# A change to a kernel

A Trainium2 kernel in raw Bass. Each change is traced through the code before it is run; then its result is given, and at the end why.

## The inputs

From the reference program:

~~~python
kernel_name = 'mk_adaln_d1_jaxref_r8_4af303'
_drawn_inputs = setup_inputs
def setup_inputs(seed: int=0):
    np.random.seed(seed)
    _w = jnp.asarray
    def _L0_attn_setup():
        import jax, jax.numpy as jnp
        import numpy as np
        D = 128
        H = 16
        HD = D // H
        EPS = 1e-06
        def _rmsnorm(x, w):
            xf = x.astype(jnp.float32)
            var = jnp.mean(xf * xf, axis=-1, keepdims=True)
            return (w * (xf * jax.lax.rsqrt(var + EPS))).astype(x.dtype)
        key = jax.random.key(seed)
        ks = jax.random.split(key, 10)
        B, N = (2, 256)
        s = 0.02
        return {'x': jax.random.normal(ks[0], (B, N, D), jnp.float32), 'Wq': jax.random.normal(ks[1], (D, D + H), jnp.float32) * s, 'bq': jnp.zeros((D + H,), jnp.float32), 'Wk': jax.random.normal(ks[2], (D, D), jnp.float32) * s, 'bk': jnp.zeros((D,), jnp.float32), 'Wv': jax.random.normal(ks[3], (D, D), jnp.float32) * s, 'bv': jnp.zeros((D,), jnp.float32), 'Wo': jax.random.normal(ks[4], (D, D), jnp.float32) * s, 'bo': jnp.zeros((D,), jnp.float32), 'qn_w': jnp.ones((HD,), jnp.float32), 'kn_w': jnp.ones((HD,), jnp.float32)}
    _L0_attn_in = _L0_attn_setup()
    def _L0_ffn_setup():
        import jax, jax.numpy as jnp
        import numpy as np
        TOP_K = 2
        key = jax.random.key(seed)
        k1, k2, k3 = jax.random.split(key, 3)
        B, S, H, E, D = (4, 128, 128, 32, 128)
        x = jax.random.normal(k1, (B, S, H), dtype=jnp.float32)
        router_w = jax.random.normal(k2, (E, H), dtype=jnp.float32) * (1.0 / np.sqrt(H))
        bound = float(np.sqrt(6.0 / ((1.0 + 0.01 ** 2) * H)))
        expert_weights = jax.random.uniform(k3, (E, H, D), dtype=jnp.float32, minval=-bound, maxval=bound)
        return {'x': x, 'router_w': router_w, 'expert_weights': expert_weights}
    _L0_ffn_in = _L0_ffn_setup()
    _L0_c = _w((lambda *s: np.random.randn(*s).astype(np.float32) * 0.05)(32, 128))
    _L0_wmod = _w((lambda *s: np.random.randn(*s).astype(np.float32) * 0.05)(128, 6 * 128) * 128 ** (-0.5))
    _d = {'L0_attn_x': _L0_attn_in['x'], 'L0_attn_Wq': _L0_attn_in['Wq'], 'L0_attn_bq': _L0_attn_in['bq'], 'L0_attn_Wk': _L0_attn_in['Wk'], 'L0_attn_bk': _L0_attn_in['bk'], 'L0_attn_Wv': _L0_attn_in['Wv'], 'L0_attn_bv': _L0_attn_in['bv'], 'L0_attn_Wo': _L0_attn_in['Wo'], 'L0_attn_bo': _L0_attn_in['bo'], 'L0_attn_qn_w': _L0_attn_in['qn_w'], 'L0_attn_kn_w': _L0_attn_in['kn_w'], 'L0_ffn_router_w': _L0_ffn_in['router_w'], 'L0_ffn_expert_weights': _L0_ffn_in['expert_weights'], 'L0_c': _L0_c, 'L0_wmod': _L0_wmod}
    _x0 = _d['L0_attn_x']
    _d['L0_attn_x'] = jax.random.normal(jax.random.fold_in(jax.random.key(seed), 1), (32, 256, 128), dtype=_x0.dtype)
    del _x0
    return _d
def setup_inputs(seed=0):
    import zlib
    import numpy as np
    out = dict(_drawn_inputs(seed))
    spreads = {'L0_attn_bq': (0.0, 0.8),
     'L0_attn_bk': (0.0, 2.0),
     'L0_attn_bv': (0.0, 0.8),
     'L0_attn_bo': (0.0, 0.3),
     'L0_attn_qn_w': (1.0, 0.6),
     'L0_attn_kn_w': (1.0, 0.6)}
    factors = {'L0_attn_Wq': 8.0, 'L0_attn_Wk': 8.0, 'L0_attn_Wv': 8.0, 'L0_attn_Wo': 8.0}
    for name, (base, spread) in spreads.items():
        noise = np.random.default_rng([zlib.crc32(name.encode()), seed]).standard_normal(out[name].shape)
        drawn = base * np.exp(spread * noise) if base else spread * noise
        out[name] = jnp.asarray(drawn.astype(out[name].dtype))
    for name, factor in factors.items():
        out[name] = (out[name] * factor).astype(out[name].dtype)
    return out
~~~

## The kernel

This version passes the check below. Parts that the changes do not touch are left out, as marked.

~~~python
import numpy as np
import concourse.bass as bass
import concourse.mybir as mybir
F32 = mybir.dt.float32
BF16 = mybir.dt.bfloat16
I32 = mybir.dt.int32
U32 = mybir.dt.uint32
ALU = mybir.AluOpType
ACT = mybir.ActivationFunctionType
AX = mybir.AxisListType
P = 128
NB, NT = 32, 256
TB = NT // P
H, HD = 16, 8
E, TOPK = 32, 2
# ... lines 16 to 24 left out
MAX_UNITS = (TOPK * TOK + E * (UR - 1)) // UR
# ... lines 26 to 29 left out
LEAST = TOPK * TOK // UR
# ... lines 31 to 44 left out
def build(nc, x, Wq, bq, Wk, bk, Wv, bv, Wo, bo, qn_w, kn_w, router_w, expert_w, c_in, wmod, out):
    from contextlib import ExitStack
    ctx = ExitStack()
    def sb(name, shape, dt=F32):
        return ctx.enter_context(nc.sbuf_tensor(name, shape, dt))
# ... lines 50 to 55 left out
    with ctx:
# ... lines 57 to 117 left out
        qn = sb("qn", [P, TB, 2 * P])
        parts = sb("parts", [P, 2, 3, NT], BF16)
        rest = sb("rest", [P, 2, NT])
        q_aug = [sb(f"q_aug{i}", [P, H, NT], BF16) for i in range(2)]
        k_aug = [sb(f"k_aug{i}", [P, H, NT], BF16) for i in range(2)]
        negmax = sb("negmax", [P, TB, H])
        msplit = sb("msplit", [P, TB, 2, H])
        mlead = sb("mlead", [P, TB, H], BF16)
        mrows = sb("mrows", [2 * H, NT], BF16)
        v_aug = [sb(f"v_aug{i}", [P, TB, H, VW]) for i in range(2)]
        eg = sb("eg", [P, 2, TB, H])
        pr = sb("pr", [P, PR, TB, NT])
        oT = sb("oT", [P, GROUPS, NT])
        den = sb("den", [P, TB, H])
        fac = sb("fac", [P, TB, H])
        on = sb("on", [P, TB, P])
        onT = sb("onT", [P, NT])
        x_o = sb("x_o", [P, 2, TB, P])
        mod_o = sb("mod_o", [P, 2, 4, P])
        xga = sb("xga", [P, TB, P])
        x1 = sb("x1", [P, 2, TB, P])
        xh2 = sb("xh2", [P, TB, P])
        h2a = sb("h2a", [P, TB, P])
        h2 = sb("h2", [P, 2, TB, P])
        h2T = sb("h2T", [P, NT])
        lg = sb("lg", [P, TB, E])
        top = sb("top", [P, TB, 8])
        topi = sb("topi", [P, TB, 8], U32)
        dlg = sb("dlg", [P, TB, E + TOPK])
        elg = sb("elg", [P, TB, E + TOPK])
        esum = sb("esum", [P, TB])
        rsum = sb("rsum", [P, TB])
        oh = sb("oh", [P, TOPK, TB, E])
        mask = sb("mask", [P, TB, E], BF16)
        carry = sb("carry", [P, E])
        rk = sb("rk", [P, TB, E])
        ohr = sb("ohr", [P, TOPK, TB, E])
        slot = sb("slot", [P, 2, TOPK * TB], U32)
        slot_all = sb("slot_all", [P, NB * TOPK * TB])
        idx_all = sb("idx_all", [P, NB * TOPK * TB])
        p_all = sb("p_all", [P, NB * TOPK * TB])
        ucount = sb("ucount", [P, E], I32)
        nunit = sb("nunit", [P, E])
        uend = sb("uend", [P, E])
        ubeg = sb("ubeg", [P, E])
        ufirst = sb("ufirst", [P, E])
        uge = sb("uge", [P, E])
        uin = sb("uin", [P, E])
        usel = sb("usel", [P, 2, E])
        ucol = sb("ucol", [P, 2])
        table = sb("table", [P, 2 * P], I32)
        xs_sb = [sb(f"xs{i}", [P, TG, P]) for i in range(XB)]
        xsT = [sb(f"xsT{i}", [P, TG * P]) for i in range(XB)]
        ys_sb = [sb(f"ys{i}", [P, TG, P]) for i in range(2)]
        NPAIR = NB * TOPK * TB
        CH = 32
        ohd = sb("ohd", [P, CH, E])
        ohd2 = sb("ohd2", [P, CH, E])
        dsl = sb("dsl", [P, NPAIR])
        gidx_f = sb("gidx_f", [P, NPAIR])
        gidx = sb("gidx", [P, NPAIR], I32)
        gi = sb("gi", [P, 2, TOPK * TB], U32)
# ... lines 180 to 186 stand in the diff
        st_ps = [ps(f"st_ps{i}", [P, TB, NT]) for i in range(3)]
        mx_ps = [ps(f"mx_ps{i}", [P, TB, NT]) for i in range(2)]
        o_ps = ps("o_ps", [P, 512])
        misc = [ps(f"misc{i}", [P, 512]) for i in range(2)]
        in_bank = [t[:].rearrange("p a b -> p (a b)") for t in st_ps] + [o_ps[:]]
        out_bank = [t[:].rearrange("p a b -> p (a b)") for t in mx_ps] + [t[:] for t in misc]
        loads, w_ld = sem("loads"), sem("w_ld")
        c_ld, wm_ld = sem("c_ld"), sem("wm_ld")
        aug_z, ones_ld = sem("aug_z"), sem("ones_ld")
        we_ld = sem("we_ld")
        perm = sem("perm")
        gp_const = sem("gp_const")
        dve_const = sem("dve_const")
        s_exp = sem("s_exp")
        s_e1 = sem("s_e1")
        s_sc = sem("s_sc")
        cT_ps, cT_done, mod_ps, mod_sb, rwT_ps, rwT_done, saT_ps, saT_d, caT_d, bias_ps, bias_sb, bias_st = (
            sem(n) for n in ("cT_ps", "cT_done", "mod_ps", "mod_sb", "rwT_ps", "rwT_done", "saT_ps", "saT_d", "caT_d", "bias_ps",
                             "bias_sb", "bias_st"))
        clamp = sem("clamp")
        mod_st = sem("mod_st")
        xp_ld = [sem(f"xp_ld{i}") for i in range(2)]
        bp_ld = [sem(f"bp_ld{i}") for i in range(2)]
        xo_ld = [sem(f"xo_ld{i}") for i in range(2)]
        st_d, mv_d, lnv_d, y_d, n1_d, n1b_d, rstd_d, shift_d, xh1_d, wqb_d = (
            sem(n) for n in ("st_d", "mv_d", "lnv_d", "y_d", "n1_d", "n1b_d", "rstd_d", "shift_d", "xh1_d", "wqb_d"))
        hT_ps, hT_d, qkv_ps, qkv_d = (sem(n) for n in ("hT_ps", "hT_d", "qkv_ps", "qkv_d"))
        sq_d, ss_d, lnm_d, r0_d, n2_d, n2b_d, rr_d, qn_d = (
            sem(n) for n in ("sq_d", "ss_d", "lnm_d", "r0_d", "n2_d", "n2b_d", "rr_d", "qn_d"))
        qkT_ps, hi_d, rest_d, mid_d, lo_d = (sem(n) for n in ("qkT_ps", "hi_d", "rest_d", "mid_d", "lo_d"))
        parts_st = sem("parts_st")
        aug_ld = [[sem(f"aug_ld{i}{j}") for j in range(2)] for i in range(2)]
        mps_r, mx_d = sem("mps_r"), sem("mx_d")
        mlead_d, mwide_d, msplit_d, mT_ps, mrows_d = (sem(n) for n in ("mlead_d", "mwide_d", "msplit_d", "mT_ps", "mrows_d"))
        mrow_ld = sem("mrow_ld")
        v_d, eg_d = sem("v_d"), sem("eg_d")
        st_r, exp_d = sem("st_r"), sem("exp_d")
        pv_d, oT_d = sem("pv_d"), sem("oT_d")
        o2_ps, den_d, fac_d, on_d = sem("o2_ps"), sem("den_d"), sem("fac_d"), sem("on_d")
        onT_ps, onT_d, wo_ps, xga_d, wob_d, x1_done = (
            sem(n) for n in ("onT_ps", "onT_d", "wo_ps", "xga_d", "wob_d", "x1_done"))
        x1_st = [sem(f"x1_st{i}") for i in range(2)]
        xh2_d, h2a_d, h2_d = (sem(n) for n in ("xh2_d", "h2a_d", "h2_d"))
        h2T_ps, h2T_d, lg_ps, lg_d, top_d, topi_d, dlg_d, elg_d, esum_d, rsum_d, p_d, idxa_d, oh_d, mask_d = (
            sem(n) for n in ("h2T_ps", "h2T_d", "lg_ps", "lg_d", "top_d", "topi_d", "dlg_d", "elg_d", "esum_d",
                             "rsum_d", "p_d", "idxa_d", "oh_d", "mask_d"))
        rank_ps, rk_d, carry_d, ohr_d, slot_d, slota_d = (
            sem(n) for n in ("rank_ps", "rk_d", "carry_d", "ohr_d", "slot_d", "slota_d"))
        scat = [sem(f"scat{i}") for i in range(2)]
        tab = sem("tab")
        tab_ps, table_d, lead_st = (sem(n) for n in ("tab_ps", "table_d", "lead_st"))
        xs_ld = [sem(f"xs_ld{i}") for i in range(XB)]
        xsT_ps, xsT_d, ye_ps, ye_d = sem("xsT_ps"), sem("xsT_d"), sem("ye_ps"), sem("ye_d")
        ys_st = [sem(f"ys_st{i}") for i in range(2)]
        look = sem("look")
        gidx_d, gi_d = sem("gidx_d"), sem("gi_d")
        yg_ld = [sem(f"yg_ld{i}") for i in range(2)]
        f_ld = [sem(f"f_ld{i}") for i in range(2)]
        yw_d, yc_d, yb_d, of_d = sem("yw_d"), sem("yc_d"), sem("yb_d"), sem("of_d")
        out_st = [sem(f"out_st{i}") for i in range(2)]
        def score_bank(b, h):
            return (h + b.par) % 3
        def score_bank_read(b, h):
            return -2 if b.par or h > 1 else -1
        def wait(eng, s, n):
            if isinstance(n, int) and n <= 0:
                return
            eng.wait_ge(s, n)
# ... lines 255 to 303 left out
        def group_rows(engine, n, lo, most):
            start = n * (UG * XB) + lo
            cols = table[0:1, start:start + UG * XB] if isinstance(start, int) else table[0:1, bass.ds(start, UG * XB)]
            return nc.values_load_multi_w_load_instructions(cols, engines=[engine], min_val=0, max_val=most,
                                                            skip_runtime_bounds_check_because="the table holds rows and columns of whole units only")[1]
        def load_group(eng, rows, i):
            for k in range(UG):
                eng.dma_start(xs_sb[i][:, k * TB:(k + 1) * TB, :],
                              xs_d[bass.ds(rows[i * UG + k], UR), :].rearrange("(p k) f -> p k f", k=TB)).then_inc(xs_ld[i], 16)
        def rows_complete(eng):
            for i in range(2):
                eng.wait_ge(scat[i], 16 * TOPK * TB * NB // 2)
# ... lines 316 to 319 left out
        def _(sp):
# ... lines 321 to 328 left out
            def load_x(dst, s, b):
                sp.dma_start(dst, x[b].rearrange("(p t) f -> p t f", t=TB) if isinstance(b, int)
                             else x[bass.ds(b, 1)].rearrange("o (p t) f -> (o p) t f", t=TB)).then_inc(s, 16)
            def mod_rows(dst, s, b, lo, n):
                row = mod_d[b, lo * P:(lo + n) * P] if isinstance(b, int) else \
                    mod_d[bass.ds(b, 1), lo * P:(lo + n) * P].rearrange("o f -> (o f)")
# ... lines 335 to 340 left out
            def load_bias(b):
# ... lines 342 to 344 left out
                row = bias_d[b.n] if isinstance(b.n, int) else bias_d[bass.ds(b.n, 1)].rearrange("o f -> (o f)")
# ... lines 346 to 354 left out
            def store_x1(b):
                wait(sp, x1_done, b.n + 1)
                dst = x1_d[b.n] if isinstance(b.n, int) else x1_d[bass.ds(b.n, 1)].rearrange("o t f -> (o t) f")
                sp.dma_start(dst.rearrange("(p t) f -> p t f", t=TB), x1[:, b.par]).then_inc(x1_st[b.par], 16)
            @of_batch
            def store_parts(b):
# ... lines 361 to 366 left out
                for a, n in enumerate(TERMS):
                    sp.dma_start(q_d[b.par, row:row + n].rearrange("a p t -> p a t"),
                                 parts[:, 0, a:a + 1, :].broadcast_to([P, n, NT])).then_inc(parts_st, 16)
# ... lines 370 to 416 left out
            def final_loads(b, nth, par):
                wait(sp, of_d, b - 1)
                src = x1_d[b] if isinstance(b, int) else x1_d[bass.ds(b, 1)].rearrange("o t f -> (o t) f")
                sp.dma_start(x1_f[:, par], src.rearrange("(p t) f -> p t f", t=TB)).then_inc(f_ld[par], 16)
                mod_rows(gb_f[:, par], f_ld[par], b, GB, 1)
            def final_store(b, par):
                wait(sp, of_d, b + 1)
                dst = out[b] if isinstance(b, int) else out[bass.ds(b, 1)].rearrange("o t f -> (o t) f")
# ... lines 425 to 436 left out
        def _(gp):
# ... lines 438 to 444 left out
            for dst, pattern, mult in (
                (iota_e, [[1, E]], 0), (iota_p, [[1, 1]], 1), (iota_c, [[P, E]], 0), (pad_row, [[1, 1]], REGION), (past_pad, [[1, 1]], UR - REGION), (unit0, [[REGION // UR, E]], 0), (carry, [[REGION, E]], 0),
            ):
                base = {"pad_row": -LEAST * REGION, "past_pad": LEAST * REGION, "unit0": 1, "carry": UR}.get(dst.name, 0)
                nc.gpsimd.iota(dst[:], pattern=pattern, base=base, channel_multiplier=mult,
# ... lines 450 to 466 left out
            def scale_wqkv(b):
# ... lines 468 to 472 left out
                nc.gpsimd.tensor_tensor(wq_b[:, b.par], wqkv[:], caT[:, bass.ds(b.n, 1)].broadcast_to([P, QKVG]),
                                        ALU.mult).then_inc(wqb_d, 1)
# ... lines 475 to 478 left out
            def norm_qk(b, t):
# ... lines 480 to 482 left out
                nc.gpsimd.tensor_tensor(
                    qn[:, t].rearrange("p (k d h) -> p k d h", k=2, h=H),
                    qkvg[:, b.par, t, 0:2 * P].rearrange("p (k d h) -> p k d h", k=2, h=H),
                    rr[:, t * 2 * H:(t + 1) * 2 * H].rearrange("p (k h) -> p k h", h=H).unsqueeze(2).broadcast_to(
                        [P, 2, HD, H]), ALU.mult).then_inc(qn_d, 1)
# ... lines 488 to 510 left out
            def x_plus_bias(b):
# ... lines 512 to 514 left out
                nc.gpsimd.tensor_tensor(xga[:], x_o[:, b.par], mod_o[:, b.par, 1:2, :].broadcast_to([P, TB, P]),
                                        ALU.add).then_inc(xga_d, 1)
            @of_batch
            def scale_wo(b):
# ... lines 519 to 521 left out
                nc.gpsimd.tensor_tensor(wo_b[:, b.par], wo[:], mod_o[:, b.par, 0, :], ALU.mult).then_inc(wob_d, 1)
            @of_batch
            def scale_ln2(b):
# ... lines 525 to 527 left out
                nc.gpsimd.tensor_tensor(h2a[:], xh2[:], mod_o[:, b.par, 3:4, :].broadcast_to([P, TB, P]),
                                        ALU.mult).then_inc(h2a_d, 1)
            @of_batch
            def shift_ln2(b):
# ... lines 532 to 534 left out
                nc.gpsimd.tensor_tensor(h2[:, b.par], h2a[:], mod_o[:, b.par, 2:3, :].broadcast_to([P, TB, P]),
                                        ALU.add).then_inc(h2_d, 1)
            @of_batch
            def less_largest(b):
# ... lines 539 to 541 left out
                nc.gpsimd.tensor_tensor(dlg[:, :, 0:E], lg[:], top[:, :, 0:1].broadcast_to([P, TB, E]), ALU.subtract).then_inc(dlg_d, 1)
                nc.gpsimd.tensor_tensor(dlg[:, :, E:E + TOPK], top[:, :, 0:TOPK], top[:, :, 0:1].broadcast_to([P, TB, TOPK]),
                                ALU.subtract).then_inc(dlg_d, 1)
            @of_batch
            def chosen(b):
# ... lines 547 to 549 left out
                nc.gpsimd.tensor_tensor(mask[:], oh[:, 0], oh[:, 1], ALU.add).then_inc(mask_d, 1)
            @of_batch
            def chosen_ranks(b):
                wait(gp, rk_d, b.n + 1)
                wait(gp, oh_d, b.n + 1)
                wait(gp, slot_d, b.n)
                gp.nop(nofuse=True)
                nc.gpsimd.tensor_tensor(ohr[:].rearrange("p j t e -> p j (t e)"), oh[:].rearrange("p j t e -> p j (t e)"),
                                rk[:].rearrange("p t e -> p (t e)").unsqueeze(1).broadcast_to([P, TOPK, TB * E]),
                                ALU.mult).then_inc(ohr_d, 1)
            @of_batch
            def keep_index(b):
                wait(gp, topi_d, b.n + 1)
                gp.nop(nofuse=True)
                nc.gpsimd.tensor_copy(idx_all[:, bass.ts(b.n, TOPK * TB)].rearrange("p (j t) -> p j t", t=TB),
                                      topi[:, :, 0:TOPK].rearrange("p t j -> p j t")).then_inc(idxa_d, 1)
            @of_batch
            def keep_weights(b):
                wait(gp, rsum_d, b.n + 1)
                gp.nop(nofuse=True)
                nc.gpsimd.tensor_tensor(p_all[:, bass.ts(b.n, TOPK * TB)].rearrange("p (j t) -> p j t", t=TB),
                                        elg[:, :, E:E + TOPK].rearrange("p t j -> p j t"),
                                        rsum[:].unsqueeze(1).broadcast_to([P, TOPK, TB]), ALU.mult).then_inc(p_d, 1)
            @of_batch
            def keep_slot(b):
                wait(gp, slot_d, b.n + 1)
                gp.nop(nofuse=True)
                nc.gpsimd.tensor_copy(slot_all[:, bass.ts(b.n, TOPK * TB)], slot[:, b.par]).then_inc(slota_d, 1)
            @of_batch
            def scatter(b, k):
                wait(gp, slot_d, b.n + 1)
                gp.nop(nofuse=True)
                nc.gpsimd.indirect_dma_start(xs_d, bass.IndirectOffsetOnAxis(ap=slot[:, b.par, k:k + 1], axis=0),
                                             h2[:, b.par, k % TB, :], None).then_inc(scat[b.par], 16)
            def step(ahead, b0, b1, b2, b3, b4, b5, b6, b7, b8):
                if b7 is not None and not (isinstance(b7.n, int) and b7.n == NB - 1):
                    scatter(b7, 3)
                copy_v(b2)
                x_plus_bias(b4)
                scale_wo(b4)
                low_part(b1)
                keep_slot(b7)
                scale_wqkv(b0)
                chosen(b6)
                scale_ln2(b5)
                keep_index(b6)
                chosen_ranks(b6)
                shift_ln2(b5)
                max_lead(b2)
                max_lead_wide(b2)
                max_rest(b2)
                scatter(b6, 0)
                scatter(b6, 1)
                keep_weights(b8)
                scatter(b6, 2)
                if b6 is not None and isinstance(b6.n, int) and b6.n == NB - 1:
                    scatter(b6, 3)
                less_largest(b6)
                norm_qk(b0, 0)
                norm_qk(b0, 1)
            run(gp, step)
            for i in range(2):
                gp.wait_ge(ys_st[i], 16 * GROUPS_E // 2)
            def gathers(b, par):
                wait(gp, gi_d, b + 1)
                wait(gp, yc_d, TB * (b - 1))
                gp.nop(nofuse=True)
                for k in range(TOPK * TB):
                    nc.gpsimd.indirect_dma_start(
                        yg[:, par, k, :], None, ys_d,
                        bass.IndirectOffsetOnAxis(ap=gi[:, par, k:k + 1], axis=0)).then_inc(yg_ld[par], 16)
            gathers(0, 0)
            gathers(1, 1)
            with gp.Fori(1, NB // 2) as n:
                for par in range(2):
                    gathers(n * 2 + par, par)
        @block.scalar
        def _(act):
            act.preload_act_table_set("natural_log_exp_and_others")
            act.wait_ge(c_ld, 16)
            nc.scalar.activation(sc[:], c_sb[:], ACT.Exp, scale=-1.0).then_inc(s_exp, 1)
            for dst, src in (
                (wqkv[:, 2 * P:3 * P], Wv), (wqkv[:, 3 * P:QKVG], Wq[:, P:P + H]),
                (bqkv[:, 2 * P:3 * P], bv.partition_broadcast(NB)), (bqkv[:, 3 * P:QKVG], bq[P:P + H].partition_broadcast(NB)),
            ):
                act.dma_start(dst, src).then_inc(w_ld, 16)
            for dst, src in ((rw[:], router_w), (wo[:], Wo), (bo_b[:], bo.partition_broadcast(NB))):
                act.dma_start(dst, src).then_inc(loads, 16)
            for k, w in enumerate((qn_w, kn_w)):
                act.dma_start(w_col[:, k:k + 1], w.unsqueeze(1).unsqueeze(2).broadcast_to([HD, H, 1])).then_inc(loads, 16)
            act.wait_ge(cT_ps, 1)
            nc.scalar.activation(cT[:], misc[0][:, 0:NB], ACT.Copy).then_inc(cT_done, 1)
            act.wait_ge(dve_const, 2)
            def zero_leads(e, n):
                leads = xs_d.rearrange("(e r) f -> e r f", r=REGION)[e:e + n, 0:UR, :]
                act.dma_start(leads.rearrange("e (p k) f -> p e (k f)", p=P),
                              zeros[:].rearrange("p (e c) -> p e c", e=LEAD_EARLY)[:, 0:n, :]).then_inc(lead_st, 16)
            def log_var(n, src, scale, eps_col, ready, tmp, tmp_d):
                wait(act, ready, n + 1)
                nc.scalar.activation(tmp, src, ACT.Ln, bias=eps[:, eps_col:eps_col + 1], scale=scale).then_inc(tmp_d, 1)
            def rsqrt_seed(n, tmp, tmp_d, dst, dst_d):
                wait(act, tmp_d, n + 1)
                nc.scalar.activation(dst, tmp, ACT.Exp, scale=-0.5).then_inc(dst_d, 1)
            def normalise(src, lo, dst, dst_d):
                for t in range(TB):
                    ins = nc.scalar.activation(dst[:, t], src[:, t], ACT.Identity, scale=rstd[:, lo + t:lo + t + 1],
                                               bias=shift[:, lo + t:lo + t + 1])
                ins.then_inc(dst_d, 1)
            @of_norms
            def norms_log(k, part, ahead, b4):
                log_var(k, mv[:, part, 1], 1.0, 0, mv_d, lnv[:, part], lnv_d)
            @of_norms
            def norms_seed(k, part, ahead, b4):
                rsqrt_seed(k, lnv[:, part], lnv_d, y[:, part], y_d)
            @of_batch
            def ln1_normalise(b):
                wait(act, shift_d, b.n + 1)
                wait(act, hT_ps, b.n)
                normalise(x_p[:, b.par], 0, xh1, xh1_d)
            @of_batch
            def h1_transposed(b):
                wait(act, hT_ps, b.n + 1)
                wait(act, qkv_ps, TB * b.n)
                nc.scalar.activation(hT[:], misc[BANK["hT"]][:, 0:NT], ACT.Copy).then_inc(hT_d, 1)
            @of_batch
            def squares(b):
                wait(act, qkv_d, TB * (b.n + 1))
                wait(act, ss_d, b.n)
                nc.scalar.activation(sq[:], qkvg[:, b.par, :, 0:2 * P], ACT.Square).then_inc(sq_d, 1)
            @of_batch
            def rms_log(b):
# ... lines 681 to 702 left out
            def gate_exp(b):
                wait(act, qkv_d, TB * (b.n + 1))
                wait(act, den_d, TB * (b.n - 1))
# ... lines 706 to 807 left out
        def _(dve):
# ... lines 809 to 812 left out
            v.tensor_scalar(sgn[:], sc[:], 1.0, None, ALU.add).then_inc(s_e1, 1)
            dve.wait_ge(s_e1, 1)
            v.reciprocal(mag[:], sgn[:]).then_inc(s_e1, 1)
            dve.wait_ge(s_e1, 2)
            v.tensor_tensor(sc[:], c_sb[:], mag[:], ALU.mult).then_inc(s_sc, 1)
            def newton_a(n, y, half, y_d, t1, t1_d):
                wait(dve, y_d, n + 1)
                v.scalar_tensor_tensor(t1, y, half, y, ALU.mult, ALU.mult).then_inc(t1_d, 1)
            def newton_b(n, var, eps_v, t1, t1_d, t2, t2_d):
                wait(dve, t1_d, n + 1)
                v.scalar_tensor_tensor(t2, var, eps_v, t1, ALU.add, ALU.mult).then_inc(t2_d, 1)
            def newton_c(n, y, t2, t2_d, dst, dst_d):
                wait(dve, t2_d, n + 1)
                v.scalar_tensor_tensor(dst, t2, 1.5, y, ALU.add, ALU.mult).then_inc(dst_d, 1)
# ... lines 827 to 858 left out
            def norms_shift(k, part, ahead, b4):
                wait(dve, rstd_d, k + 1)
                v.scalar_tensor_tensor(shift[:, part], mv[:, part, 0], -1.0, rstd[:, part], ALU.mult, ALU.mult).then_inc(shift_d, 1)
# ... lines 862 to 875 left out
            v.tensor_tensor(bias[:], st_ps[0][0:NB].rearrange("p a b -> p (a b)")[:, 0:QKVG], bqkv[:], ALU.add).then_inc(bias_sb, 1)
            dve.wait_ge(mod_ps, 1)
            v.tensor_copy(mod[:, GA * P:GABO * P], o_ps[0:NB, 0:P]).then_inc(clamp, 1)
            v.tensor_copy(mod[:, SB * P:MODS * P], o_ps[0:NB, P:4 * P]).then_inc(clamp, 1)
            dve.wait_ge(clamp, 2)
            k = 2
            for col in (CB,):
                m = mod[:, col * P:(col + 1) * P]
                v.tensor_scalar(m, m, 1.0, None, ALU.add).then_inc(mod_sb, 1)
            for col in (GA, GB):
                m = mod[:, col * P:(col + 1) * P]
                for ins in (
                    lambda: v.tensor_scalar(sgn[:], m, 0.0, 2.0, ALU.is_ge, ALU.mult),
                    lambda: v.scalar_tensor_tensor(mag[:], m, -1.0, m, ALU.mult, ALU.max),
                    lambda: v.tensor_scalar(mag[:], mag[:], 0.25, None, ALU.max),
                    lambda: v.scalar_tensor_tensor(m, sgn[:], -1.0, mag[:], ALU.add, ALU.mult),
                ):
                    ins().then_inc(clamp, 1)
                    k += 1
                    dve.wait_ge(clamp, k)
            dve.wait_ge(loads, 16 * 5)
            v.tensor_tensor(mod[:, GABO * P:SB * P], mod[:, GA * P:GABO * P], bo_b[0:NB, :], ALU.mult).then_inc(mod_sb, 1)
            v.memset(zeros[:], 0.0).then_inc(dve_const, 1)
            @of_batch
            def qkv_out(b, t):
                wait(dve, v_d, b.n - 1)
                wait(dve, eg_d, b.n - 1)
                wait(dve, qn_d, TB * (b.n - 1))
                wait(dve, bp_ld[b.par], 16 * (b.nth + 1))
                wait(dve, qkv_ps, TB * b.n + t + 1)
                v.tensor_tensor(qkvg[:, b.par, t], misc[BANK[f"qkv{t}"]][:, 0:QKVG], bias_p[:, b.par], ALU.add).then_inc(qkv_d, 1)
            @of_batch
            def square_sums(b):
                wait(dve, sq_d, b.n + 1)
                v.tensor_reduce(ss[:].rearrange("p (k h) -> p k h", h=H),
                                sq[:].rearrange("p t (k d h) -> p (t k) h d", k=2, h=H), AX.X, ALU.add).then_inc(ss_d, 1)
            @of_batch
            def rms_newton_a(b):
                newton_a(b.n, r0[:], -0.5 / HD, r0_d, n2[:], n2_d)
            @of_batch
            def rms_newton_b(b):
                newton_b(b.n, ss[:], RMS_EPS * HD, n2[:], n2_d, n2b[:], n2b_d)
            @of_batch
            def rms_newton_c(b):
                wait(dve, qn_d, TB * b.n)
                newton_c(b.n, r0[:], n2b[:], n2b_d, rr[:], rr_d)
            @of_batch
            def rest_part(b):
                wait(dve, hi_d, 2 * (b.n + 1))
                wait(dve, lo_d, b.n)
                for k in range(2):
                    ins = v.scalar_tensor_tensor(rest[:, k], misc[BANK["qkT"]][:, k * NT:(k + 1) * NT], w_col[:, k:k + 1],
                                                 parts[:, k, 0], ALU.mult, ALU.subtract)
                ins.then_inc(rest_d, 1)
            @of_batch
            def max_head(b, h):
                wait(dve, mps_r, H * b.n + h + 1)
                if h == 0:
                    wait(dve, msplit_d, b.n)
                v.tensor_reduce(negmax[:, :, h], mx_ps[h % 2][:], AX.X, ALU.max, negate=True).then_inc(mx_d, 1)
            def heads_out(qc):
                return misc[BANK[f"o2{qc}"]][:].rearrange("p (h w) -> p h w", w=VW)
            @of_batch
            def denominator(b, qc):
                wait(dve, eg_d, b.n + 1)
                wait(dve, o2_ps, TB * b.n + qc + 1)
# ... lines 942 to 953 stand in the diff
            @of_batch
            def residual(b):
                wait(dve, xga_d, b.n + 1)
                wait(dve, xh2_d, b.n - 1)
                wait(dve, x1_st[b.par], 16 * b.nth)
                wait(dve, wo_ps, b.n + 1)
                v.tensor_tensor(x1[:, b.par], misc[BANK["wo"]][:, 0:NT].rearrange("p (t f) -> p t f", f=P), xga[:],
                                ALU.add).then_inc(x1_done, 1)
            @of_batch
            def logits_out(b):
                wait(dve, lg_ps, b.n + 1)
                wait(dve, dlg_d, 2 * b.n)
                v.tensor_copy(lg[:].rearrange("p t e -> p (t e)"), misc[BANK["lg"]][:, 0:TB * E]).then_inc(lg_d, 1)
            @of_batch
            def top_logits(b):
                wait(dve, lg_d, b.n + 1)
                dve.nop(nofuse=True)
                for t in range(TB):
                    ins = v.max(top[:, t], lg[:, t])
                ins.then_inc(top_d, 1)
            @of_batch
            def top_experts(b):
                wait(dve, top_d, b.n + 1)
                wait(dve, idxa_d, b.n)
                dve.nop(nofuse=True)
                for t in range(TB):
                    ins = v.max_index(topi[:, t], top[:, t], lg[:, t])
                ins.then_inc(topi_d, 1)
            @of_batch
            def one_hot(b):
                wait(dve, topi_d, b.n + 1)
                wait(dve, mask_d, b.n)
                wait(dve, ohr_d, b.n)
                v.tensor_tensor(oh[:], iota_e[:].unsqueeze(1).unsqueeze(1).broadcast_to([P, TOPK, TB, E]),
                                topi[:, :, 0:TOPK].rearrange("p t j -> p j t").unsqueeze(3).broadcast_to([P, TOPK, TB, E]),
                                ALU.is_equal).then_inc(oh_d, 1)
            @of_batch
            def router_sum(b):
                wait(dve, elg_d, b.n + 1)
                v.tensor_reduce(esum[:], elg[:, :, 0:E], AX.X, ALU.add).then_inc(esum_d, 1)
            @of_batch
            def router_inverse(b):
                wait(dve, esum_d, b.n + 1)
                wait(dve, p_d, b.n)
                v.reciprocal(rsum[:], esum[:]).then_inc(rsum_d, 1)
            @of_batch
            def ranks(b):
                wait(dve, rank_ps, b.n + 1)
                wait(dve, ohr_d, b.n)
                wait(dve, carry_d, b.n)
                v.tensor_tensor(rk[:], misc[BANK["rank"]][:, 0:TB * E].rearrange("p (t e) -> p t e", e=E),
                                carry[:].unsqueeze(1).broadcast_to([P, TB, E]), ALU.add).then_inc(rk_d, 1)
            @of_batch
            def add_counts(b):
                wait(dve, rk_d, b.n + 1)
                v.tensor_tensor(carry[:], misc[BANK["rank"]][:, TB * E:(TB + 1) * E], carry[:], ALU.add).then_inc(carry_d, 1)
            @of_batch
            def slot_number(b):
                wait(dve, ohr_d, b.n + 1)
                wait(dve, slota_d, b.n - 1)
                wait(dve, scat[b.par], 64 * b.nth)
                with nc.allow_low_precision(reason="slot numbers are whole and below 2**24"):
                    v.tensor_reduce(slot[:, b.par].rearrange("p (j t) -> p j t", t=TB), ohr[:], AX.X, ALU.add).then_inc(slot_d, 1)
            steps = [0]
            def chained(ins, s=tab, n=steps):
                ins.then_inc(s, 1)
                n[0] += 1
                dve.wait_ge(s, n[0])
            def unit_tables():
                dve.wait_ge(gp_const, 11)
                dve.wait_ge(carry_d, NB)
                chained(v.tensor_scalar(ucount[:], carry[:], 1.0 / UR, 0.5 - 0.5 / UR, ALU.mult, ALU.add))
                chained(v.tensor_tensor(nunit[:], ucount[:], unit0[:], ALU.subtract))
                chained(v.tensor_tensor_scan(uend[:], ones_f[:, 0:E], nunit[:], 0.0, ALU.mult, ALU.add))
                chained(v.tensor_tensor(ubeg[:], uend[:], nunit[:], ALU.subtract))
                chained(v.scalar_tensor_tensor(ufirst[:], uend[:], -float(UR), carry[:], ALU.mult, ALU.add))
                chained(v.tensor_scalar(uge[:], ubeg[:], iota_p[:, 0:1], None, ALU.is_le))
                chained(v.scalar_tensor_tensor(uin[:], uend[:], iota_p[:, 0:1], uge[:], ALU.is_gt, ALU.mult))
                v.scalar_tensor_tensor(usel[:, 0], ufirst[:], past_pad[:, 0:1], uin[:], ALU.add, ALU.mult)
                chained(v.tensor_tensor(usel[:, 1], iota_c[:], uin[:], ALU.mult))
                chained(v.tensor_reduce(ucol[:], usel[:], AX.X, ALU.add))
                chained(v.tensor_tensor(ucol[:, 0:1], ucol[:, 0:1], pad_row[:], ALU.add))
                assert steps[0] == TABLE_STEPS
            def step(ahead, b0, b1, b2, b3, b4, b5, b6, b7, b8):
                max_head(b2, 4)
                top_logits(b6)
                max_head(b2, 5)
                max_head(b2, 6)
                rest_part(b1)
                max_head(b2, 7)
                denominator(b4, 0)
# ... lines 1045 to 1054 stand in the diff
                max_head(b2, 11)
                max_head(b2, 12)
                max_head(b2, 13)
                ranks(b6)
                max_head(b2, 14)
                add_counts(b6)
                max_head(b2, 15)
                residual(b4)
                router_sum(b8)
                qkv_out(b0, 0)
                router_inverse(b8)
                slot_number(b6)
                if b6 is not None and isinstance(b6.n, int) and b6.n == NB - 1:
                    unit_tables()
                qkv_out(b0, 1)
                norms_stats(ahead, b4)
                norms_aggregate(ahead, b4)
                square_sums(b0)
                max_head(b1, 0)
                max_head(b1, 1)
                rms_newton_a(b0)
                norms_newton_a(ahead, b4)
                rms_newton_b(b0)
                norms_newton_b(ahead, b4)
                norms_newton_c(ahead, b4)
                rms_newton_c(b0)
                norms_shift(ahead, b4)
                max_head(b1, 2)
                max_head(b1, 3)
                logits_out(b5)
            run(dve, step)
            dve.wait_ge(tab_ps, 1)
            v.tensor_copy(table[0:1, :], o_ps[0:1, 0:2 * P]).then_inc(table_d, 1)
            nlook = [0]
            def rows_out(g, i):
                wait(dve, xsT_ps, g + 1)
                wait(dve, ye_ps, g - (XB - 1))
                v.tensor_copy(xsT[i][:], in_bank[i]).then_inc(xsT_d, 1)
            dve.wait_ge(slota_d, NB)
            dve.wait_ge(idxa_d, NB)
            dve.wait_ge(p_d, NB)
            def look_up(k):
                c, part = divmod(k, 3)
                pairs = slice(c * CH, (c + 1) * CH)
                if c == NPAIR // CH:
                    chained(v.tensor_tensor(gidx_f[:], slot_all[:], dsl[:], ALU.subtract), look, nlook)
                elif part == 0:
                    chained(v.tensor_tensor(ohd[:], iota_e[:].unsqueeze(1).broadcast_to([P, CH, E]),
                                            idx_all[:, pairs].unsqueeze(2).broadcast_to([P, CH, E]), ALU.is_equal), look, nlook)
                elif part == 1:
                    chained(v.tensor_tensor(ohd2[:], ohd[:], ufirst[:].unsqueeze(1).broadcast_to([P, CH, E]), ALU.mult), look, nlook)
                else:
                    chained(v.tensor_reduce(dsl[:, pairs], ohd2[:], AX.X, ALU.add), look, nlook)
            for g in range(GROUPS_E):
                rows_out(g, g % XB)
                k = g - GROUPS_E // 2
                if 0 <= k <= 3 * NPAIR // CH:
                    look_up(k)
            def gather_rows(b, par, first):
                if not first:
                    dve.wait_ge(yg_ld[par], 64 * (b // 2) if isinstance(b, int) else b)
                v.tensor_copy(gi[:, par], gidx_f[:, bass.ts(b, TOPK * TB)]).then_inc(gi_d, 1)
# ... lines 1117 to 1130 stand in the diff
                v.tensor_tensor(of[:, par], yb[:], x1_f[:, par], ALU.add).then_inc(of_d, 1)
            v.tensor_copy(gi[:, 0], gidx_f[:, 0:TOPK * TB]).then_inc(gi_d, 1)
            v.tensor_copy(gi[:, 1], gidx_f[:, TOPK * TB:2 * TOPK * TB]).then_inc(gi_d, 1)
            def combine_and_next(b, nth, par, more):
                combine(b, nth, par)
                if more:
                    v.tensor_copy(gi[:, par], gidx_f[:, bass.ts(b + 2, TOPK * TB)]).then_inc(gi_d, 1)
            for par in range(2):
                combine_and_next(par, 0, par, True)
            with dve.Fori(1, NB // 2 - 1) as n:
                for par in range(2):
                    combine_and_next(n * 2 + par, n, par, True)
            for par in range(2):
                combine_and_next(NB - 2 + par, NB // 2 - 1, par, False)
        @block.tensor
        def _(pe):
            t_ = nc.tensor
            pe.wait_ge(gp_const, 4)
            pe.wait_ge(s_sc, 1)
            t_.transpose(misc[0][:, 0:NB], sc[:], ident[0:NB, 0:NB]).then_inc(cT_ps, 1)
            pe.wait_ge(cT_done, 1)
            pe.wait_ge(wm_ld, 16)
            for k in range(2):
                last = t_.matmul(misc[1][:, k * NB:(k + 1) * NB], wm[:, k * P:(k + 1) * P], cT[:], start=True, stop=True)
            last.then_inc(saT_ps, 1)
            t_.matmul(o_ps[0:NB, :], cT[:], wm[:, 2 * P:6 * P], start=True, stop=True).then_inc(mod_ps, 1)
            pe.wait_ge(perm, 4)
            pe.wait_ge(saT_d, 1)
            t_.matmul(st_ps[0][0:NB].rearrange("p a b -> p (a b)")[:, 0:QKVG], saT[:], wqkv[:], start=True, stop=True).then_inc(bias_ps, 1)
            pe.wait_ge(loads, 16 * 5)
            t_.transpose(misc[0][:, 0:E], rw[:], ident[0:E, 0:E]).then_inc(rwT_ps, 1)
            free = [(rwT_done, 1), (caT_d, 1)]
            def emptied(item, b):
                return {
                    "hT": (hT_d, b.n + 1), "qkv0": (qkv_d, TB * b.n + 1), "qkv1": (qkv_d, TB * b.n + 2),
                    "qkT": (rest_d, b.n + 1), "mT": (mrows_d, b.n + 1), "o20": (on_d, TB * b.n + 1), "o21": (on_d, TB * b.n + 2),
                    "onT": (onT_d, b.n + 1), "wo": (x1_done, b.n + 1), "h2T": (h2T_d, b.n + 1), "lg": (lg_d, b.n + 1),
                    "rank": (carry_d, b.n + 1),
                }[item]
            def take(item, b):
                bank = BANK[item]
                if free[bank] is not None:
                    wait(pe, *free[bank])
                free[bank] = emptied(item, b)
                return misc[bank]
            @of_batch
            def transpose_h1(b):
                wait(pe, xh1_d, b.n + 1)
                bank = take("hT", b)
                for t in range(TB):
                    last = t_.transpose(bank[:, t * P:(t + 1) * P], xh1[:, t], ident[:])
                last.then_inc(hT_ps, 1)
            transpose_h1(Batch(0, 0, 0))
            @of_batch
            def project(b, t):
                wait(pe, hT_d, b.n + 1)
                wait(pe, wqb_d, b.n + 1)
                bank = take(f"qkv{t}", b)
                t_.matmul(bank[:, 0:QKVG], hT[:, t * P:(t + 1) * P], wq_b[:, b.par], start=True, stop=True).then_inc(qkv_ps, 1)
            @of_batch
            def transpose_qk(b):
                wait(pe, qn_d, TB * (b.n + 1))
# ... lines 1193 to 1198 left out
            def scores_q(b, h):
# ... lines 1200 to 1203 left out
                for qc in range(TB):
                    last = t_.matmul(mx_ps[h % 2][:, qc], q_aug[b.par][0:MROW, h, qc * P:(qc + 1) * P],
# ... lines 1206 to 1208 left out
            def transpose_max(b):
                wait(pe, msplit_d, b.n + 1)
                bank = take("mT", b)
                for qc in range(TB):
                    last = t_.transpose(bank[0:2 * H, qc * P:(qc + 1) * P], msplit[:, qc].rearrange("p a h -> p (a h)"), ident[:])
# ... lines 1214 to 1242 left out
            def transpose_out(b, qc):
                wait(pe, oT_d, GROUPS * (b.n + 1))
                bank = take(f"o2{qc}", b)
                for g in range(GROUPS):
                    last = t_.transpose(bank[:, g * P:(g + 1) * P], oT[:, g, qc * P:(qc + 1) * P], ident[:])
                last.then_inc(o2_ps, 1)
            @of_batch
            def transpose_on(b):
                wait(pe, on_d, TB * (b.n + 1))
                bank = take("onT", b)
                for qc in range(TB):
                    last = t_.transpose(bank[:, qc * P:(qc + 1) * P], on[:, qc], ident[:])
                last.then_inc(onT_ps, 1)
            @of_batch
            def project_out(b):
# ... lines 1258 to 1260 left out
                for qc in range(TB):
                    last = t_.matmul(bank[:, qc * P:(qc + 1) * P], onT[:, qc * P:(qc + 1) * P], wo_b[:, b.par], start=True, stop=True)
# ... lines 1263 to 1354 left out
            def expert_out(g, cols, i):
# ... lines 1356 to 1358 left out
                for k in range(TG):
                    last = t_.matmul(out_bank[i][:, k * P:(k + 1) * P], xsT[i][:, k * P:(k + 1) * P],
                                     we[:, bass.ds(cols[i * UG + k // TB], P)], start=True, stop=True)
# ... lines 1362 to 1394 left out
~~~

## The check

Each version is built for the chip and then run in the instruction-level simulator with its race detector on. The run must end, and the outputs must be finite and agree with the reference within bounds. A version can fail by a data race, a semaphore race, a deadlock, NaN or inf, wrong values, a read of memory that it has not written, or a refusal by the build. The simulator fills memory that was never written with NaN and refuses most reads of bytes that still belong to an earlier tile.

## Change 1, to the kernel above

~~~diff
--- before.py
+++ after.py
@@ -180,7 +180,7 @@
         yg = sb("yg", [P, 2, TOPK * TB, P])
         x1_f = sb("x1_f", [P, 2, TB, P])
         gb_f = sb("gb_f", [P, 2, P])
-        yw = sb("yw", [P, TB, P])
+        yw = sb("yw", [P, TOPK * TB, P])
         yc = sb("yc", [P, TB, P])
         yb = sb("yb", [P, TB, P])
         of = sb("of", [P, 2, TB, P])
@@ -942,12 +942,12 @@
                 v.scalar_tensor_tensor(den[:, qc], eg[:, b.par, qc], 1.0, heads_out(qc)[:, :, HD], ALU.add,
                                        ALU.mult).then_inc(den_d, 1)
             @of_batch
-            def factor(b, qc):
-                wait(dve, den_d, TB * b.n + qc + 1)
-                v.reciprocal(fac[:, qc], den[:, qc]).then_inc(fac_d, 1)
+            def factor(b):
+                wait(dve, den_d, TB * (b.n + 1))
+                v.reciprocal(fac[:], den[:]).then_inc(fac_d, 1)
             @of_batch
             def gated_out(b, qc):
-                wait(dve, fac_d, TB * b.n + qc + 1)
+                wait(dve, fac_d, b.n + 1)
                 wait(dve, onT_ps, b.n)
                 v.tensor_tensor(on[:, qc].rearrange("p (h d) -> p h d", d=HD), heads_out(qc)[:, :, 0:HD],
                                 fac[:, qc].unsqueeze(2).broadcast_to([P, H, HD]), ALU.mult).then_inc(on_d, 1)
@@ -1045,10 +1045,9 @@
                 max_head(b2, 8)
                 top_experts(b6)
                 denominator(b4, 1)
-                factor(b4, 0)
                 max_head(b2, 9)
                 max_head(b2, 10)
-                factor(b4, 1)
+                factor(b4)
                 gated_out(b4, 0)
                 gated_out(b4, 1)
                 one_hot(b6)
@@ -1117,14 +1116,11 @@
             def combine(b, nth, par):
                 wait(dve, yg_ld[par], 64 * (nth + 1))
                 wait(dve, f_ld[par], 32 * (nth + 1))
-                for t in range(TB):
-                    v.tensor_scalar(yw[:, t], yg[:, par, t], p_all[:, bass.ds(b * (TOPK * TB) + t, 1)], None,
-                                    ALU.mult).then_inc(yw_d, 1)
-                for t in range(TB):
-                    wait(dve, yw_d, TB * b + t + 1)
-                    v.scalar_tensor_tensor(yc[:, t], yg[:, par, TB + t], p_all[:, bass.ds(b * (TOPK * TB) + TB + t, 1)],
-                                           yw[:, t], ALU.mult, ALU.add).then_inc(yc_d, 1)
-                wait(dve, yc_d, TB * (b + 1))
+                pairs = p_all[:, bass.ds(b * (TOPK * TB), TOPK * TB)]
+                v.tensor_tensor(yw[:], yg[:, par], pairs.unsqueeze(2).broadcast_to([P, TOPK * TB, P]), ALU.mult).then_inc(yw_d, 1)
+                wait(dve, yw_d, b + 1)
+                v.tensor_tensor(yc[:], yw[:, 0:TB], yw[:, TB:TOPK * TB], ALU.add).then_inc(yc_d, 1)
+                wait(dve, yc_d, b + 1)
                 v.tensor_tensor(yb[:], yc[:], gb_f[:, par].unsqueeze(1).broadcast_to([P, TB, P]), ALU.mult).then_inc(yb_d, 1)
                 wait(dve, yb_d, b + 1)
                 wait(dve, out_st[par], 16 * nth)
~~~

### Trace

1. The diff, hunk by hunk.
   - `yw` grows from `[P, TB, P]` to `[P, TOPK * TB, P]`.
   - `factor` loses `qc`. It waits `den_d` at `TB * (b.n + 1)`, does one reciprocal over `[P, TB, H]`, and adds one to `fac_d` per batch. `gated_out` waits `fac_d` at `b.n + 1`.
   - In the DVE `step`, `factor(b4, 0)` goes and `factor(b4)` stands where `factor(b4, 1)` stood.
   - `combine` does one multiply of four pair rows into `yw`, then one add of its halves into `yc`. `yw_d` and `yc_d` now rise by 1 per batch, where each rose by `TB` = 2.

2. Space and shape of `yw`. Per partition it was 2·128·4 = 1024 bytes and is now 4·128·4 = 2048, so growth is 1 KiB. The total cannot be formed from the printed lines, since several allocations are left out. The multiply writes all of `yw[:]`, [P, 4, 128], from `yg[:, par]`, [P, 4, 128], and from `pairs` [P, 4] broadcast to [P, 4, 128]. Both inputs lie in SBUF and cover 128 partitions from the start of each tensor, so they start in the same quadrant. The add reads `yw[:, 0:2]` and `yw[:, 2:4]`, both just written. No unwritten byte is read.

3. Does the pair order still match? `keep_weights` writes `p_all` as `(j t)`, column 4b + 2j + t. `gathers` fills `yg[:, par, k]` from slot column k, which is also `(j t)`. So `yw` row k = 2j + t is weight times row, and rows 0 and 1 (j = 0) plus rows 2 and 3 (j = 1) give the sum per t. The values agree with the old formula.

4. `factor` and `gated_out`. Batch 0: `denominator(b, 0)` and `denominator(b, 1)` bring `den_d` to 2. `factor` waits 2·(0+1) = 2, then `fac_d` becomes 1, and both `gated_out` calls wait 1. Batch 5: `den_d` 12, `fac_d` 6. Batch 31: `den_d` 64, `fac_d` 32. In `step`, `denominator(b4, 1)` precedes `factor(b4)`, so the DVE never waits on its own later work.
   Could the next batch overwrite `fac` or `den` while it is read? The readers are earlier instructions on the same DVE queue, and waits put the later write behind them: `gated_out` waits on `fac_d` before the next batch's `denominator` rewrites `den`, and `residual` waits on `wo_ps`, which PE raises after `transpose_on` has waited on `on_d`, before the next batch's `factor` rewrites `fac`. `factor` reads both halves after both increments, so its read of freshly written `den` is covered by a semaphore. `gate_exp` waits `TB * (b.n - 1)` on `den_d`, which still rises by 2 per batch. `reciprocal` touches SBUF only, so no PSUM bank is involved. This area closes.

5. `yw_d` in the new `combine`. The call for b makes it b+1, and `wait(dve, yw_d, b + 1)` follows directly: 1 at b = 0, 17 at b = 16, 32 at b = 31. `yc_d` likewise reaches b+1, matched by `wait(dve, yc_d, b + 1)`. Inside the DVE the counts balance. `yw` for batch b+1 is written after `yc_d` reached b+1, so after the add read it.

6. Who else waits on `yc_d`? `gathers` on gpsimd, which the diff does not touch:
   `wait(gp, gi_d, b + 1)`
   `wait(gp, yc_d, TB * (b - 1))`.
   It guards the reuse of `yg[:, par]`. In the old code, `combine(b - 2)` finishing gave `yc_d` = 2(b - 1), exactly the awaited value. Now the same event gives only b - 1. Does the producer ever reach the doubled value in time?

7. First trips.
   - `gathers(0, 0)`: threshold -2, skipped by `n <= 0`.
   - `gathers(1, 1)`: threshold 0, skipped.
   - Fori n = 1, par = 0, b = 2: needs `gi_d` ≥ 3 and `yc_d` ≥ 2. `combine(0)` and `combine(1)` use the first two gathers and make `yc_d` = 2; `gi_d` reaches 3 after `combine(0)` and 4 after `combine(1)`. This goes through, with `combine(1)` needed where `combine(0)` sufficed before.
   - Fori n = 1, par = 1, b = 3: needs `gi_d` ≥ 4, met, and `yc_d` ≥ 2·(3-1) = 4.

8. What does the DVE do meanwhile? `combine(2)` waits `yg_ld[0]` at 64·2 = 128; `gathers(2, 0)` supplies four increments of 16, so it proceeds and `yc_d` becomes 3. Then `combine(3)`, nth = 1, par = 1, waits `yg_ld[1]` at 128. Only `gathers(1, 1)` has run on that parity, giving 64. The other 64 come from `gathers(3, 1)`, which waits for `yc_d` = 4, and that fourth increment comes only after `combine(3)` has passed its wait. Each waits for the other.

9. Can anything break the cycle? The printed `yc_d` increment is the single one in `combine`. The final loads wait `of_d` at `b - 1`; for b = 3 that is 2, already met, so the SP is not the missing party and cannot supply `yg_ld[1]` or `yc_d` either. A later trip would be worse: b = 16 wants 30 where `combine(14)` gives 15, and b = 31 wants 60 where the whole kernel makes 32.

10. Does another fault come before the hang? Reuse of `yg[:, 0]` by `gathers(2)` waits for a count that implies `combine(1)`, hence the multiply of `combine(0)`, is complete; no race. `gi[:, 0]` is rewritten after `combine(0)` waited for all 64 of `yg_ld[0]`, so the earlier gathers have read it. The threshold is too strict, never too loose, so neither stale data nor a data race arises from it.

11. Weighing. The router and attention edits close, and so does the pair arithmetic. The doubled threshold in `gathers` against a `yc_d` that now counts once per batch stops gpsimd at b = 3 and DVE in `combine(3)` on every schedule. The forecast is a deadlock in the final combining phase.

Verdict before the run: it deadlocks (chance of passing: 2 in 100).

### Result

The version deadlocked.

~~~text
DeadlockException: Deadlock detected!
simulate(): machine quiescent with 5 timeline(s) still parked — deadlock:
  Core 0: PL waits for DVE, DVE waits for PL.
  The program has branches, so an instruction said to be still to come may never run.
  Core 0: PL is stuck at I-2219 (EventSemaphore, just before kernel.py:618): yc_d (Sem238) is 3 and must be >= 4. DVE I-6401 (TensorTensor, kernel.py:1122) adds 1 on each pass of its loop, and DVE is stuck in that loop at I-6419; 3 more instructions would add to it.
  Core 0: DVE is stuck at I-6419 (EventSemaphore, just before kernel.py:1120): yg_ld1 (Sem234) is 64 and must be >= 128. PL I-2222 (DMACopy, kernel.py:618) would add 16, but comes 2 instructions after I-2219, where PL is stuck; 3 more instructions would add to it.
  Core 0: PE is stuck at I-10280 (EventSemaphore, just after kernel.py:1356): barrier_Pool_Activation_PE_DVE_SP_release (Sem97) is 0 and must be >= 1. PL I-10287 (EventSemaphore) would add 4, but comes 14 instructions after I-2219, where PL is stuck.
  Core 0: SP is stuck at I-10323 (FusedRegOps, just before kernel.py:425): of_d (Sem240) is 3 and must be >= 4. DVE I-6408 (TensorTensor, kernel.py:1127) adds 1 on each pass of its loop, and DVE is stuck in that loop at I-6419; 3 more instructions would add to it.
  Core 0: ACT is stuck at I-10278 (EventSemaphore, just after kernel.py:802): barrier_Pool_Activation_PE_DVE_SP_release (Sem97) is 0 and must be >= 1. PL I-10287 (EventSemaphore) would add 4, but comes 14 instructions after I-2219, where PL is stuck.
~~~

## Trying a fix

Steps 6 to 8 found this fault. The message has PL at `yc_d` 3 of 4, the threshold `TB * (b - 1)` at b = 3, and DVE at `yg_ld1` 64 of 128 in `combine(3)`. The wait in `gathers` has to count one increment per batch, so b - 1.

~~~diff
--- before.py
+++ after.py
@@ -613,5 +613,5 @@
             def gathers(b, par):
                 wait(gp, gi_d, b + 1)
-                wait(gp, yc_d, TB * (b - 1))
+                wait(gp, yc_d, b - 1)
                 gp.nop(nofuse=True)
                 for k in range(TOPK * TB):
~~~

At b = 3 the wait becomes 2, which `combine(1)` supplies, and at b = 31 it becomes 30, which `combine(29)` supplies. The count still implies that the multiply reading `yg[:, par]` has finished, because the add that raises `yc_d` waits `yw_d` first. For b = 0 and 1 the wait is skipped as before. What stays open is a wait on `fac_d`, `yw_d` or `yc_d` in a line left out; the run got past the attention phase, which makes one unlikely. Chance of passing: 93 in 100.

The patched version passed the check.

The run confirms that b - 1 is reachable on every trip and still protects `yg`; the patched version was not run on a chip. The patch cures the fault and keeps the whole change. The new add reads only `yw`, so waiting for it asks one instruction more than the reuse of `yg` needs.

## Why change 1 failed

The deciding rule comes from the code's semaphore counts: a wait has to ask for a value that its producer reaches before the producer itself needs what stands behind the wait.

Before the change, the adds in `combine` raised the count by `TB` per batch, in step with the factor in `gathers`, and their completion covered every read of the `yg` half about to be refilled.

A chip would hang too (not run): the Trainium skill's page on debugging hangs lists unsatisfiable semaphore waits as a cause.

The trace in hindsight. The forecast was right. Steps 6 to 8 decided it, by setting an untouched threshold against the new count and running the first looped trips; they hold, as do the later pairs of step 9. Step 2 left the space total unformed because allocations are left out; the pass of the patched version, with the same `yw`, settles that. It also bears out the pair order of step 3 and the `factor` merge of step 4 in the simulator, though no run tested either alone.

To carry over. When a change merges instructions so that a semaphore rises fewer times per batch, recompute every wait on that semaphore on all engines, including unchanged lines, and run the first looped trips by hand because early thresholds can still be met.
